# Semaphore threshold for the expert-bias matmul in the gate-transpose path (PE and ACT, batch loop and tail)

A Trainium2 kernel in raw Bass, reviewed for correctness before it was run.

## The reference

~~~python
import numpy as np
import jax
import jax.numpy as jnp
def _softmax(x, axis=-1):
    return jax.nn.softmax(x, axis=axis)
def _gelu(x):
    return jax.nn.gelu(x, approximate=True)
def _silu(x):
    return jax.nn.silu(x)
def _sigmoid(x):
    return jax.nn.sigmoid(x)
def _layernorm(x, axis=-1, eps=1e-05):
    m = jnp.mean(x, axis=axis, keepdims=True)
    v = jnp.var(x, axis=axis, keepdims=True)
    return (x - m) / jnp.sqrt(v + eps)
def _scatter_add(tgt, idx, src, axis=0):
    return tgt.at[idx].add(src)
def _segment_sum(src, seg, n):
    return jax.ops.segment_sum(src, seg, n)
kernel_name = 'mk_conv_attn_hybrid_d2_conv_nchw128_r2_78ef41'
def setup_inputs(seed: int=0):
    np.random.seed(seed)
    _w = jnp.asarray
    def _rec_inputs():
        import jax
        import jax.numpy as jnp
        _gk = jax.random.key(seed)
        x = -0.0005207 + 1.001 * jax.random.normal(jax.random.fold_in(_gk, 1), (4, 64, 32, 32), jnp.float32)
        return x
    x = _rec_inputs()
    def _L0_conv_setup():
        import jax, jax.numpy as jnp
        import numpy as np
        B, C, H, W = (4, 64, 32, 32)
        MEDIA_C = 32
        key = jax.random.key(seed)
        ks = jax.random.split(key, 5)
        return {'x': jax.random.normal(ks[0], (B, C, H, W), dtype=jnp.float32), 'wq': jax.random.normal(ks[1], (MEDIA_C, C), dtype=jnp.float32) * (1.0 / np.sqrt(C)), 'wk': jax.random.normal(ks[2], (MEDIA_C, C), dtype=jnp.float32) * (1.0 / np.sqrt(C)), 'wv': jax.random.normal(ks[3], (MEDIA_C, C), dtype=jnp.float32) * (1.0 / np.sqrt(C)), 'wo': jax.random.normal(ks[4], (C, MEDIA_C), dtype=jnp.float32) * (1.0 / np.sqrt(MEDIA_C))}
    _L0_conv_all = _L0_conv_setup()
    _L0_conv_in = {k: v for k, v in _L0_conv_all.items() if k in ('wq', 'wk', 'wv', 'wo')}
    del _L0_conv_all
    def _L1_attn_setup():
        import jax, jax.numpy as jnp
        import numpy as np
        key = jax.random.key(seed)
        inputs = jax.random.normal(key, (4, 2048, 64), dtype=jnp.float32)
        return {'inputs': inputs}
    _L1_attn_all = _L1_attn_setup()
    _L1_attn_in = {k: v for k, v in _L1_attn_all.items() if k in ()}
    del _L1_attn_all
    def _L1_ffn_setup():
        import jax, jax.numpy as jnp
        import numpy as np
        B, N, D, C, E, K = (8, 4096, 64, 64, 8, 2)
        key = jax.random.key(seed)
        k0, k1, k2 = jax.random.split(key, 3)
        x = jax.random.normal(k0, (B, N, D), dtype=jnp.float32)
        router_w = jax.random.normal(k1, (D, E), dtype=jnp.float32) * 0.05
        router_b = jnp.zeros((E,), dtype=jnp.float32)
        expert_w = jax.random.normal(k2, (E, D, C), dtype=jnp.float32) * (1.0 / np.sqrt(D))
        expert_b = jnp.zeros((E, C), dtype=jnp.float32)
        return {'x': x, 'router_w': router_w, 'router_b': router_b, 'expert_w': expert_w, 'expert_b': expert_b}
    _L1_ffn_all = _L1_ffn_setup()
    _L1_ffn_in = {k: v for k, v in _L1_ffn_all.items() if k in ('router_w', 'router_b', 'expert_w', 'expert_b')}
    del _L1_ffn_all
    return {'x': x, 'L0_conv_wq': _L0_conv_in['wq'], 'L0_conv_wk': _L0_conv_in['wk'], 'L0_conv_wv': _L0_conv_in['wv'], 'L0_conv_wo': _L0_conv_in['wo'], 'L1_ffn_router_w': _L1_ffn_in['router_w'], 'L1_ffn_router_b': _L1_ffn_in['router_b'], 'L1_ffn_expert_w': _L1_ffn_in['expert_w'], 'L1_ffn_expert_b': _L1_ffn_in['expert_b']}
def reference(x, L0_conv_wq, L0_conv_wk, L0_conv_wv, L0_conv_wo, L1_ffn_router_w, L1_ffn_router_b, L1_ffn_expert_w, L1_ffn_expert_b):
    import jax
    import jax.numpy as jnp
    def _L0_conv_ref(x, wq, wk, wv, wo):
        import jax, jax.numpy as jnp
        import numpy as np
        B, C, H, W = (4, 64, 32, 32)
        MEDIA_C = 32
        b, c, h, w = x.shape
        n = h * w
        xf = x.reshape(b, c, n)
        q = jnp.einsum('mc,bcn->bmn', wq, xf)
        k = jnp.einsum('mc,bcn->bmn', wk, xf)
        v = jnp.einsum('mc,bcn->bmn', wv, xf)
        att = jnp.einsum('bmi,bmj->bij', k, q)
        att = jax.nn.softmax(att, axis=2)
        agg = jnp.einsum('bij,bmj->bmi', att, v)
        out = x + jnp.einsum('cm,bmn->bcn', wo, agg).reshape(b, c, h, w)
        return out
    def _L1_attn_ref(inputs):
        import jax, jax.numpy as jnp
        import numpy as np
        scores = jnp.einsum('bqd,bkd->bqk', inputs, inputs)
        weights = jax.nn.softmax(scores, axis=-1)
        out = jnp.einsum('bqk,bkd->bqd', weights, inputs)
        return out
    def _L1_ffn_ref(x, router_w, router_b, expert_w, expert_b):
        import jax, jax.numpy as jnp
        import numpy as np
        B, N, D, C, E, K = (8, 4096, 64, 64, 8, 2)
        router_probs = jax.nn.softmax(x @ router_w + router_b, axis=-1)
        top_p, top_i = jax.lax.top_k(router_probs, K)
        top_p = top_p / jnp.sum(top_p, axis=-1, keepdims=True)
        expert_out = jnp.einsum('bnd,edc->bnec', x, expert_w) + expert_b
        gathered = jnp.take_along_axis(expert_out, top_i[..., None], axis=2)
        return jnp.einsum('bnk,bnkc->bnc', top_p, gathered)
    def _gn(v, G=32, eps=1e-05):
        B_, C_, H_, W_ = v.shape
        g = v.reshape(B_, G, C_ // G, H_, W_)
        m = jnp.mean(g, axis=(2, 3, 4), keepdims=True)
        s = jnp.var(g, axis=(2, 3, 4), keepdims=True)
        return ((g - m) / jnp.sqrt(s + eps)).reshape(v.shape)
    def _ln_c(v, eps=1e-06):
        m = jnp.mean(v, axis=1, keepdims=True)
        s = jnp.var(v, axis=1, keepdims=True)
        return (v - m) / jnp.sqrt(s + eps)
    def _ln_t(v, eps=1e-05):
        m = jnp.mean(v, axis=-1, keepdims=True)
        s = jnp.var(v, axis=-1, keepdims=True)
        return (v - m) / jnp.sqrt(s + eps)
    def _to_tokens(v):
        B_, C_, H_, W_ = v.shape
        return v.reshape(B_, C_, H_ * W_).transpose(0, 2, 1)
    def _from_tokens(t, like):
        B_, C_, H_, W_ = like.shape
        return t.transpose(0, 2, 1).reshape(B_, C_, H_, W_)
    x = _L0_conv_ref(x, L0_conv_wq, L0_conv_wk, L0_conv_wv, L0_conv_wo)
    t = _to_tokens(x)
    t = t + _L1_attn_ref(_ln_t(t))
    t = t + _L1_ffn_ref(_ln_t(t), L1_ffn_router_w, L1_ffn_router_b, L1_ffn_expert_w, L1_ffn_expert_b)
    x = _from_tokens(t, x)
    return x
_drawn_inputs = setup_inputs
def setup_inputs(seed=0):
    import zlib
    import numpy as np
    out = dict(_drawn_inputs(seed))
    spreads = {'L1_ffn_router_b': (0.0, 0.1), 'L1_ffn_expert_b': (0.0, 0.274)}
    factors = {}
    for name, (base, spread) in spreads.items():
        noise = np.random.default_rng([zlib.crc32(name.encode()), seed]).standard_normal(out[name].shape)
        drawn = base * np.exp(spread * noise) if base else spread * noise
        out[name] = jnp.asarray(drawn.astype(out[name].dtype))
    for name, factor in factors.items():
        out[name] = (out[name] * factor).astype(out[name].dtype)
    return out
~~~

## The kernel before

This version failed with a data race:

~~~text
RaceCondition: Single-core race (core 0)
READ(gate_t) without proper synchronization with prior op WRITE(gate_t) which is Activation instruction #52, but this READ is only synchronized with Activation instructions through #51.
Prior Instruction I-1059 : ACT Activation wait:S[ring_filled]>=R[Activation_tmp_1056] out=[dt.float32@gate_t_set:[[128, 64], [1, 128]]] in=[dt.float32@ring_set:[[3072, 64], [1, 128]], 0, 1, 0] func=ActivationFunctionType.Copy  update:S[gates_transposed]++1
Current Instruction I-734 :  PE Matmult wait:S[gates_transposed]>=R[PE_tmp_403] out=[dt.float32@acc2_set:[[512, 128], [1, 512]]] in=[dt.float32@eb_blk_set:[[512, 64], [1, 512]], dt.float32@gate_t_set:[[128, 64], [1, 128]]] start_tensor_calc=True stop_tensor_calc=True tile_size=(64, 128) tile_position=(0, 0)  update:S[expert_bias_summed]++1
~~~

Parts that the change does not touch are left out, as marked.

~~~python
from contextlib import ExitStack
import concourse.bass as bass
from concourse import mybir
ALU = mybir.AluOpType
ACT = mybir.ActivationFunctionType
AX = mybir.AxisListType
F32 = mybir.dt.float32
F32R = mybir.dt.float32r
F16 = mybir.dt.float16
P = 128
B, C, N, M, E = 4, 64, 1024, 32, 8
CHUNK = 512
T = N // P
EPS = 1e-5
ONE = M
ROW = 3 * M
SHIFT = float(C) / 2
LOWEST = -3.0e38
RING = 3
MX_AT = [[0], [1], [2, 3], [4], [5], [6], [7], []]
FIRST = ["w3", "wo", "q", "k", "vx"] + [f"mx{i}" for i in range(T)] + ["mrow"] + [f"st{j}" for j in range(T)] + ["po"]
BODY = ["q", "k", "vx", "uT"]
LAST = ["uT"]
# ... lines 24 to 34 left out
def build(nc, x, wq, wk, wv, wo, rw, rb, ew, eb, out):
    ctx = ExitStack()
    with ctx:
        def sb(name, shape, dt=F32):
            return ctx.enter_context(nc.sbuf_tensor(name, shape, dt))
        def sem(name):
            return ctx.enter_context(nc.semaphore(name))
# ... lines 42 to 110 left out
        ring = ctx.enter_context(nc.psum_tensor("ring", [P, RING, 2, CHUNK], F32))
        acc1 = ctx.enter_context(nc.psum_tensor("acc1", [P, CHUNK], F32))
        acc2 = ctx.enter_context(nc.psum_tensor("acc2", [P, CHUNK], F32))
# ... lines 114 to 163 left out
        s_gate = sem("gates_ready")
        s_gt = sem("gates_transposed")
        s_gb = sem("expert_bias_summed")
        s_gbs = sem("ybias_ready")
# ... lines 168 to 174 left out
        RELEASE = {"w3": (s_wts, 3, 3), "wo": (s_wblk, 2, 2), "q": (s_qks, 2, 1), "k": (s_qks, 2, 2), "vx": (s_vx, 2, 2),
                   "mrow": (s_mrow, 1, 1), "po": (s_po, 1, 1), "uT": (s_z, 2, 2), "oT": (s_oT, 1, 1),
                   "wT": (s_ws, 1, 1), "rt": (s_lg, 1, 1), "gT": (s_gt, 1, 2), "yT": (s_ob, 1, 2), "yT-": (s_ob, 1, 2)}
        RELEASE.update({f"mx{i}": (s_mx, T, i + 1) for i in range(T)})
        RELEASE.update({f"st{j}": (s_p1, T, j + 1) for j in range(T)})
        RELEASE.update({f"s{j}": (s_p2, T, j + 1) for j in range(T)})
        RELEASE.update({f"e{g}": (s_prod, T // 2, T // 2 + g + 1) for g in range(T // 2)})
        NEXT = {"q", "k", "vx", "mrow", "po"} | {f"mx{i}" for i in range(T)} | {f"st{j}" for j in range(T)}
# ... lines 183 to 201 left out
                self.n += 1
                instruction.then_inc(self.s, 1)
                self.engine.wait_ge(self.s, self.base + self.n)
            def end(self):
                assert self.n == self.per, (self.n, self.per)
        block = ctx.enter_context(nc.Block())
        @block.sync
        def _(sp):
            for h in range(2):
                sp.dma_start(xin[h * C:(h + 1) * C, 0, :], x[0].rearrange("c h w -> c (h w)")).then_inc(s_x[0], 16)
                for n, w in enumerate((wq, wk, wv)):
                    sp.dma_start(w3[n * M:(n + 1) * M, h, :], w).then_inc(s_w3, 16)
            sp.wait_ge(s_const, 1)
            for h in range(2):
                sp.dma_start(wo4[:, 2 * h, :], wo).then_inc(s_wol, 16)
            for b in range(1, B):
                for h in range(2):
                    sp.dma_start(xin[h * C:(h + 1) * C, b, :], x[b].rearrange("c h w -> c (h w)")).then_inc(s_x[b], 16)
            for h in range(2):
                sp.dma_start(e_in[h * C:(h + 1) * C, :, :], ew.rearrange("e d c -> d e c")).then_inc(s_ew, 16)
                sp.dma_start(r_in[h * C:(h + 1) * C, :], rw).then_inc(s_ew, 16)
            sp.dma_start(rb_all[:, :], rb.rearrange("(a e) -> a e", a=1).to_broadcast([P, E])).then_inc(s_ew, 16)
            for t in range(T):
                sp.dma_start(eb_in[t * E:(t + 1) * E, :], eb).then_inc(s_ew, 16)
            def store(b, image):
                sp.wait_ge(s_ob, b + 2)
                for h in range(2):
                    sp.dma_start(image[:, h * CHUNK:(h + 1) * CHUNK], ob[h * C:(h + 1) * C, :]).then_inc(s_out, 16)
                sp.wait_ge(s_out, 2 * 16 * (b + 1))
                sp.sem_inc(s_ob_free, 1)
            flat = out.rearrange("b c h w -> (b c) (h w)")
            sp.sem_inc(s_ob_free, 2)
            with sp.Fori(0, B - 1) as i:
                store(i, flat[bass.ds(i * C, C), :])
            store(B - 1, flat[(B - 1) * C:B * C, :])
        @block.gpsimd
        def _(pool):
            pool.memset(wo4[:, :, :], 0.0).then_inc(s_const, 1)
            pool.memset(ident[:, :], 0.0).then_inc(s_pool, 1)
            pool.wait_ge(s_pool, 1)
            pool.affine_select(out=ident[:, :], in_=ident[:, :], compare_op=ALU.not_equal, fill=1.0, base=0,
                               pattern=[[-1, P]], channel_multiplier=1).then_inc(s_const, 1)
            pool.memset(nmax[:, :, :].bitcast(F32), 0.0)
            pool.memset(val[:, :, M + 1:C], 0.0)
            pool.memset(val[:, :, ONE:ONE + 1], 1.0).then_inc(s_const, 1)
            pool.memset(wo_blk[:, :, :], 0.0).then_inc(s_const, 1)
            pool.memset(minus_half[:, :], -0.5)
            pool.memset(y[:, :, :], 0.0).then_inc(s_y, 1)
            pool.memset(gate[:, T:2 * T, :], 0.0)
            pool.memset(xin[:, B, :], 0.0)
            for e in range(E):
                last = pool.memset(ramp[:, :, e:e + 1], float(E - e))
            pool.memset(tile_mask[:, :], 1.0).then_inc(s_pool, 1)
            pool.wait_ge(s_pool, 2)
            pool.affine_select(out=tile_mask[:, :], in_=tile_mask[:, :], compare_op=ALU.is_ge, fill=0.0, base=0,
                               pattern=[[-E, T]], channel_multiplier=1).then_inc(s_pool, 1)
            pool.wait_ge(s_pool, 3)
            pool.affine_select(out=tile_mask[:, :], in_=tile_mask[:, :], compare_op=ALU.is_ge, fill=0.0, base=E - 1,
                               pattern=[[E, T]], channel_multiplier=-1).then_inc(s_const, 1)
            def rstd(b, s_ve, s_rs, sm):
                pool.wait_ge(s_ve, b + 1)
                pool.tensor_tensor(sm[:, 3, :], sm[:, 2, :], minus_half[:, :], ALU.pow).then_inc(s_rs, 1)
            def sum_experts(b, more):
                tree = Steps(pool, s_tree, 2 * (T // 2) + 1, b)
                for g in range(T // 2):
                    if g == 3 and more:
                        rstd(b + 1, s_ve1, s_rs1, sm1)
                    pool.wait_ge(s_prod, (T // 2) * (b + 1) + g + 1)
                    p = prod[:, g % 2]
                    pool.tensor_tensor(half[:, :, :, :], p[:, :, 0:4, :], p[:, :, 4:8, :], ALU.add).then_inc(s_half, 1)
                    pool.wait_ge(s_half, (T // 2) * b + g + 1)
                    tree.then(pool.tensor_tensor(quart[:, :, :, :], half[:, :, 0:2, :], half[:, :, 2:4, :], ALU.add))
                    tree.then(pool.tensor_tensor(ysum[:, 2 * g:2 * g + 2, :], quart[:, :, 0, :], quart[:, :, 1, :], ALU.add))
                tree.then(pool.tensor_tensor(yres[:, :, :], ysum[:, :, :], tok2[:, :, :], ALU.add))
                tree.end()
                pool.wait_ge(s_gbs, b + 1)
                pool.tensor_tensor(y[:, :, :], yres[:, :, :], ybias[:, :, :], ALU.add).then_inc(s_y, 1)
            rstd(0, s_ve1, s_rs1, sm1)
            with pool.Fori(0, B - 1) as i:
                rstd(i, s_ve2, s_rs2, sm2)
                sum_experts(i, True)
            rstd(B - 1, s_ve2, s_rs2, sm2)
            sum_experts(B - 1, False)
        @block.tensor
        def _(pe):
            def take(part, name, i):
                k, _, before = place(part, name, i)
                if before:
                    pe.wait_ge(*release(*before))
                return ring[:, k]
            def flat(buf):
                return buf.rearrange("p a n -> p (a n)")
            def project(part, i, b):
                for which, name in ((0, "q"), (1, "k")):
                    buf = take(part, name, i)
                    if which == 0:
                        pe.wait_ge(s_xs, b + 1)
                    for h in range(2):
                        rows = xst[:, h * CHUNK:(h + 1) * CHUNK]
                        pe.matmul(buf[0:ROW, h, :], w1[:, which].rearrange("p r m -> p (r m)"), rows, start=True, stop=False)
                        mm = pe.matmul(buf[0:ROW, h, :], w2[:, which].rearrange("p r m -> p (r m)"), rows, start=False, stop=True)
                    mm.then_inc(s_fill, 1)
                buf = take(part, "vx", i)
                for tile in range(T):
                    toks = xst[:, col(tile):col(tile) + P]
                    o = (tile % 4) * (M + C)
                    pe.matmul(buf[:, tile // 4, o:o + M + C], toks, vx1[:, :], start=True, stop=False)
                    mm = pe.matmul(buf[:, tile // 4, o:o + M + C], toks, vx2[:, :], start=False, stop=True)
                mm.then_inc(s_fill, 1)
            def max_scores(part, i, b, tile):
                buf = take(part, f"mx{tile}", i)
                if tile == 0:
                    pe.wait_ge(s_qks, 2 * (b + 1))
                for h in range(2):
                    mm = pe.matmul(buf[:, h, :], kst[0:ROW, col(tile):col(tile) + P], qst[0:ROW, h * CHUNK:(h + 1) * CHUNK],
                                   start=True, stop=True)
                mm.then_inc(s_fill, 1)
            def max_row(part, i, b):
                buf = take(part, "mrow", i)
                pe.wait_ge(s_nm, 2 * (b + 1))
                for tile in range(T):
                    c = col(tile)
                    mm = pe.matmul(flat(buf)[0:ROW + 2, c:c + P], nmax[:, tile, :], ident_r[:, :], start=True, stop=True)
                mm.then_inc(s_fill, 1)
            def scores1(part, i, b, j):
                buf = take(part, f"st{j}", i)
                if j == 0:
                    pe.wait_ge(s_mrow, b + 1)
                for h in range(2):
                    mm = pe.matmul(buf[:, h, :], qst[0:ROW + 2, col(j):col(j) + P], kst[0:ROW + 2, h * CHUNK:(h + 1) * CHUNK],
                                   start=True, stop=True)
                mm.then_inc(s_fill, 1)
            def weigh(acc, stationary, prob, j, s_p, s_sum, b):
                pe.wait_ge(s_p, T * b + j + 1)
                for h in range(2):
                    mm = pe.matmul(acc[h * C:(h + 1) * C, :], stationary[:, j, :], prob[:, j % 2, h * CHUNK:(h + 1) * CHUNK],
                                   start=(j == 0), stop=(j == T - 1))
                if j == T - 1:
                    mm.then_inc(s_sum, 1)
            def project_out(part, i, b):
                buf = take(part, "po", i)
                pe.wait_ge(s_agg, b + 1)
                for t in range(4):
                    o = (t % 2) * 2 * (C + 1)
                    mm = pe.matmul(buf[:, t // 2, o:o + 2 * (C + 1)], agg[:, t * P:(t + 1) * P],
                                   wo_blk[:, :, :].rearrange("p h c -> p (h c)"), start=True, stop=True)
                mm.then_inc(s_fill, 1)
            def u_transposed(part, i, b):
                buf = take(part, "uT", i)
                pe.wait_ge(s_u, b + 1)
                for which in range(2):
                    half_buf = buf[:, which, :].bitcast(F16)
                    for tile in range(T):
                        c = col(tile)
                        mm = pe.transpose(half_buf[:, c:c + P], uhl[:, tile, which:which + 2, :].rearrange("p a c -> p (a c)"),
                                          ident_h[:, :])
                mm.then_inc(s_fill, 1)
            def scores2(part, i, b, j):
                buf = take(part, f"s{j}", i)
                if j == 0:
                    pe.wait_ge(s_z, 2 * (b + 1))
                z = zst[:, col(j):col(j) + P]
                for h in range(2):
                    pe.matmul(buf[:, h, :], z, zst[:, h * CHUNK:(h + 1) * CHUNK], start=True, stop=False)
                    mm = pe.matmul(buf[:, h, :], z, zsw[:, h * CHUNK:(h + 1) * CHUNK], start=False, stop=True)
                mm.then_inc(s_fill, 1)
            y_flat = y[:, :, :].rearrange("p t c -> p (t c)")
            def back_transposed(part, i, name, src, s_src, value):
                buf = take(part, name, i)
                pe.wait_ge(s_src, value)
                for t in range(4):
                    mm = pe.transpose(buf[:, 0, t * P:(t + 1) * P], src[:, t * P:(t + 1) * P], ident[:, :])
                mm.then_inc(s_fill, 1)
            def w_transposed(part, i, b):
                buf = take(part, "wT", i)
                pe.wait_ge(s_w, b + 1)
                for tile in range(T):
                    c = col(tile)
                    mm = pe.transpose(flat(buf)[:, c:c + P], wdup[:, tile].rearrange("p a c -> p (a c)"), ident[:, :])
                mm.then_inc(s_fill, 1)
            def route(part, i, b):
                buf = take(part, "rt", i)
                pe.wait_ge(s_ws, b + 1)
                for tile in range(T):
                    toks = wst[:, col(tile):col(tile) + P]
                    pe.matmul(buf[:, 0, tile * E:(tile + 1) * E], toks, r1[:, :], start=True, stop=False)
                    mm = pe.matmul(buf[:, 0, tile * E:(tile + 1) * E], toks, r2[:, :], start=False, stop=True)
                mm.then_inc(s_fill, 1)
            def experts(part, i, b, g):
                buf = take(part, f"e{g}", i)
                for h in range(2):
                    toks = wst[:, col(2 * g + h):col(2 * g + h) + P]
                    pe.matmul(buf[:, h, :], toks, e1[:, :], start=True, stop=False)
                    mm = pe.matmul(buf[:, h, :], toks, e2[:, :], start=False, stop=True)
                mm.then_inc(s_fill, 1)
            def gates_transposed(part, i, b):
                buf = take(part, "gT", i)
                pe.wait_ge(s_gate, b + 1)
                pe.transpose(buf[:, 0, 0:P], gate[:, :, :].rearrange("p t e -> p (t e)"), ident[:, :]).then_inc(s_fill, 1)
            def expert_bias(b):
                pe.wait_ge(s_gt, b + 1)
                pe.matmul(acc2[:, :], gate_t[:, :], eb_blk[:, :, :].rearrange("p t c -> p (t c)"),
                          start=True, stop=True).then_inc(s_gb, 1)
            buf = take("first", "w3", 0)
            pe.wait_ge(s_const, 2)
            pe.wait_ge(s_w3, 6 * 16)
            pe.transpose(buf[:, 0, 0:ROW], w3[:, :, :].rearrange("p a c -> p (a c)"), ident[0:ROW, 0:ROW]).then_inc(s_fill, 1)
            buf = take("first", "wo", 0)
            pe.wait_ge(s_wol, 2 * 16)
            pe.transpose(buf[:, 0, 0:C], wo4[:, :, :].rearrange("p a m -> p (a m)"), ident[0:C, 0:C]).then_inc(s_fill, 1)
            pe.wait_ge(s_wts, 3)
            project("first", 0, 0)
            for tile in range(T):
                max_scores("first", 0, 0, tile)
            max_row("first", 0, 0)
            for j in range(T):
                scores1("first", 0, 0, j)
                if j:
                    weigh(acc1, val, prob1, j - 1, s_p1, s_av1, 0)
            weigh(acc1, val, prob1, T - 1, s_p1, s_av1, 0)
            pe.wait_ge(s_wblk, 2)
            project_out("first", 0, 0)
            pe.wait_ge(s_es, 3)
            for name in FIRST[-RING:]:
                pe.wait_ge(*release(name, "first", 0))
            with pe.Fori(0, B - 1) as i:
                project("body", i, i + 1)
                u_transposed("body", i, i)
                for j in range(T):
                    scores2("body", i, i, j)
                    if j:
                        weigh(acc2, u, prob2, j - 1, s_p2, s_av2, i)
                    for tile in MX_AT[j]:
                        max_scores("body", i, i + 1, tile)
                    if j == 3:
                        back_transposed("body", i, "yT-", y_flat, s_y, i + 1)
                max_row("body", i, i + 1)
                weigh(acc2, u, prob2, T - 1, s_p2, s_av2, i)
                for j in range(T):
                    scores1("body", i, i + 1, j)
                    if j:
                        weigh(acc1, val, prob1, j - 1, s_p1, s_av1, i + 1)
                    if j == 0:
                        back_transposed("body", i, "oT", att2, s_att2, i + 1)
                    if j == 3:
                        w_transposed("body", i, i)
                    if j == 5:
                        route("body", i, i)
                    if j == 6:
                        experts("body", i, i, 0)
                    if j == 7:
                        experts("body", i, i, 1)
                weigh(acc1, val, prob1, T - 1, s_p1, s_av1, i + 1)
                experts("body", i, i, 2)
                project_out("body", i, i + 1)
                gates_transposed("body", i, i)
                experts("body", i, i, 3)
                expert_bias(i)
            b = B - 1
            u_transposed("last", b, b)
            for j in range(T):
                scores2("last", b, b, j)
                if j:
                    weigh(acc2, u, prob2, j - 1, s_p2, s_av2, b)
                if j == 3:
                    back_transposed("last", b, "yT-", y_flat, s_y, b + 1)
            weigh(acc2, u, prob2, T - 1, s_p2, s_av2, b)
            back_transposed("last", b, "oT", att2, s_att2, b + 1)
            w_transposed("last", b, b)
            route("last", b, b)
            experts("last", b, b, 0)
            gates_transposed("last", b, b)
            experts("last", b, b, 1)
            expert_bias(b)
            experts("last", b, b, 2)
            experts("last", b, b, 3)
            back_transposed("last", b, "yT", y_flat, s_y, b + 2)
        @block.scalar
        def _(act):
            def filled(part, name, i):
                k, n, _ = place(part, name, i)
                act.wait_ge(s_fill, n + 1)
                return ring[:, k]
            def flat(buf):
                return buf.rearrange("p a n -> p (a n)")
            def round_x(slot):
                act.activation(xst[:, :], slot, ACT.Copy).then_inc(s_xr, 1)
            def round_qk(part, i):
                act.activation(qst[0:ROW, :], flat(filled(part, "q", i))[0:ROW, :], ACT.Copy).then_inc(s_qkr, 1)
                act.activation(kst[0:ROW, :], flat(filled(part, "k", i))[0:ROW, :], ACT.Copy).then_inc(s_qkr, 1)
            def values(part, i, b):
                buf = filled(part, "vx", i)
                b4 = buf[:, :, 0:4 * (M + C)].rearrange("p a (t c) -> p a t c", c=M + C)
                act.activation(val[:, :, 0:M].rearrange("p (a t) c -> p a t c", a=2), b4[:, :, :, 0:M],
                               ACT.Copy).then_inc(s_vx, 1)
                act.wait_ge(s_tk1, b)
                act.activation(xt[:, :, :].rearrange("p (a t) c -> p a t c", a=2), b4[:, :, :, M:M + C],
                               ACT.Copy).then_inc(s_vx, 1)
            def max_row(part, i):
                buf = filled(part, "mrow", i)
                act.activation(kst[ROW:ROW + 2, :], flat(buf)[ROW:ROW + 2, :], ACT.Copy).then_inc(s_mrow, 1)
            def exp1(part, i, j):
                act.activation(prob1[:, j % 2, :], flat(filled(part, f"st{j}", i)), ACT.Exp).then_inc(s_p1, 1)
            def exp2(part, i, j):
                act.activation(prob2[:, j % 2, :], flat(filled(part, f"s{j}", i)), ACT.Exp, bias=shift[:, :],
                               accum_out=rsum2[:, j:j + 1]).then_inc(s_p2, 1)
            def copy_sums(dst, src, s_sum, b, s_ready):
                act.wait_ge(s_sum, b + 1)
                act.activation(dst, src, ACT.Copy).then_inc(s_ready, 1)
            def stack_swapped(part, i):
                buf = filled(part, "uT", i)
                act.activation(zsw[:, :], buf[:, 1, :].bitcast(F16), ACT.Copy).then_inc(s_z, 1)
            def round_w(part, i):
                act.activation(wst[:, :], flat(filled(part, "wT", i)), ACT.Copy).then_inc(s_wr, 1)
            def gap_exp(b):
                act.wait_ge(s_gap, b + 1)
                act.activation(gm[:, 5, :], gm[:, 4, :], ACT.Exp).then_inc(s_eg, 1)
            def copy_gates(part, i):
                buf = filled(part, "gT", i)
                act.activation(gate_t[:, :], buf[0:T * E, 0, 0:P], ACT.Copy).then_inc(s_gt, 1)
            def result(part, name, i, image):
                buf = filled(part, name, i)
                act.wait_ge(s_ob_free, image + 1)
                act.activation(ob[:, :], buf[:, 0, :], ACT.Copy).then_inc(s_ob, 1)
            act.wait_ge(s_x[0], 32)
            act.wait_ge(s_const, 2)
            round_x(xin[:, 0, :])
            buf = filled("first", "w3", 0)
            for r in range(3):
                act.activation(w1[:, :, r, :], buf[:, 0, 0:2 * M].rearrange("p (a m) -> p a m", a=2), ACT.Copy).then_inc(s_wr1, 1)
            act.activation(vx1[:, 0:M], buf[:, 0, 2 * M:3 * M], ACT.Copy).then_inc(s_wr1, 1)
            round_qk("first", 0)
            values("first", 0, 0)
            act.wait_ge(s_x[1], 32)
            round_x(xin[:, 1, :])
            act.wait_ge(s_ew, (5 + T) * 16)
            act.activation(e1[:, :], e_in[:, :, :].rearrange("p e c -> p (e c)"), ACT.Copy).then_inc(s_er, 1)
            act.activation(r1[:, :], r_in[:, :], ACT.Copy).then_inc(s_er, 1)
            act.activation(gate_t[:, :], ident[0:T * E, :], ACT.Copy).then_inc(s_gt, 1)
            max_row("first", 0)
            for j in range(T):
                exp1("first", 0, j)
            copy_sums(agg[:, :], acc1[:, :], s_av1, 0, s_agg)
            for b in range(2, B):
                act.wait_ge(s_x[b], 32)
            with act.Fori(0, B - 1) as i:
                round_qk("body", i)
                values("body", i, i + 1)
                stack_swapped("body", i)
                for j in range(T):
                    exp2("body", i, j)
                    if j == 4:
                        result("body", "yT-", i, i)
                    if j == 5:
                        round_x(xin[:, bass.ds(i + 2, 1), :].rearrange("p a n -> p (a n)"))
                max_row("body", i)
                copy_sums(att2[:, :], acc2[:, :], s_av2, i, s_att2)
                for j in range(T):
                    exp1("body", i, j)
                    if j == 3:
                        round_w("body", i)
                    if j == 6:
                        gap_exp(i)
                copy_sums(agg[:, :], acc1[:, :], s_av1, i + 1, s_agg)
                copy_gates("body", i)
                copy_sums(ybias[:, :, :].rearrange("p t c -> p (t c)"), acc2[:, :], s_gb, i, s_gbs)
            b = B - 1
            stack_swapped("last", b)
            for j in range(T):
                exp2("last", b, j)
                if j == 4:
                    result("last", "yT-", b, b)
            copy_sums(att2[:, :], acc2[:, :], s_av2, b, s_att2)
            round_w("last", b)
            gap_exp(b)
            copy_gates("last", b)
            copy_sums(ybias[:, :, :].rearrange("p t c -> p (t c)"), acc2[:, :], s_gb, b, s_gbs)
            result("last", "yT", b, b + 1)
        @block.vector
        def _(dve):
            def filled(part, name, i):
                k, n, _ = place(part, name, i)
                dve.wait_ge(s_fill, n + 1)
                return ring[:, k]
            def flat(buf):
                return buf.rearrange("p a n -> p (a n)")
            def wide(a, n):
                return a.unsqueeze(2).to_broadcast([P, T, n])
            def split_x(b, slot):
                dve.wait_ge(s_xr, b + 1)
                lo = xst[C:P, :]
                dve.tensor_tensor(lo, slot, lo.bitcast(F32), ALU.subtract).then_inc(s_xs, 1)
            def split_q(part, i, b):
                buf = filled(part, "q", i)
                dve.wait_ge(s_qkr, 2 * b + 1)
                lo = qst[M:2 * M, :]
                dve.tensor_tensor(lo, flat(buf)[M:2 * M, :], lo.bitcast(F32), ALU.subtract).then_inc(s_qks, 1)
            def split_k(part, i, b):
                buf = filled(part, "k", i)
                dve.wait_ge(s_qkr, 2 * b + 2)
                lo = kst[2 * M:3 * M, :]
# ... lines 603 to 776 left out
_INS = ["x", "L0_conv_wq", "L0_conv_wk", "L0_conv_wv", "L0_conv_wo", "L1_ffn_router_w", "L1_ffn_router_b",
        "L1_ffn_expert_w", "L1_ffn_expert_b"]
def kernel(**inputs):
# ... lines 780 to 785 left out
    for name in _INS:
        a = _np.ascontiguousarray(inputs[name])
        arrays[f"in_{name}"] = a
        args.append(nc.dram_tensor(f"in_{name}", a.shape, _mybir.dt.from_np(a.dtype), kind="ExternalInput").ap())
    shape = inputs["x"].shape
    args.append(nc.dram_tensor("out_0", shape, _mybir.dt.float32, kind="ExternalOutput").ap())
# ... lines 792 to 794 left out
~~~

## The change

The expert bias of each batch is one PE matmul of the transposed gates `gate_t` with the block-diagonal bias `eb_blk`, written to `acc2` and copied by ACT into `ybias` for the Pool sum. `gates_transposed` is raised once in the prologue, by an ACT copy into `gate_t`, and once more per batch by `copy_gates`. The edit sets the threshold in `expert_bias` so that batch b's matmul starts after batch b's copy, in line with the offset of 2 that `RELEASE["gT"]` already uses.

~~~diff
--- before.py
+++ after.py
@@ -398,9 +398,9 @@
                 buf = take(part, "gT", i)
                 pe.wait_ge(s_gate, b + 1)
                 pe.transpose(buf[:, 0, 0:P], gate[:, :, :].rearrange("p t e -> p (t e)"), ident[:, :]).then_inc(s_fill, 1)
             def expert_bias(b):
-                pe.wait_ge(s_gt, b + 1)
+                pe.wait_ge(s_gt, b + 2)
                 pe.matmul(acc2[:, :], gate_t[:, :], eb_blk[:, :, :].rearrange("p t c -> p (t c)"),
                           start=True, stop=True).then_inc(s_gb, 1)
             buf = take("first", "w3", 0)
             pe.wait_ge(s_const, 2)
~~~

## The check

The check is the build for the chip, then a run in the instruction-level simulator with its race detector on. The run must end, and the outputs must be finite and agree with the reference within bounds. The ways it can end:

A. it passes
B. a data race: two accesses to the same memory (SBUF, PSUM or DRAM) that nothing orders, a PSUM bank conflict among them
C. a semaphore race: a wait that different increments can meet, or an increment or clear that is not ordered with a wait and can change what the wait sees
D. deadlock or hang: instructions wait on each other for ever, whether the build finds the cycle, the simulator stops, or the run times out
E. NaN or inf turns up in an output or on the way
F. wrong values: finite, but they differ from the reference by more than the check allows
G. a read of memory that was never written or still holds another tile's data, or an access out of bounds
H. the build refuses the kernel: no space, an operand or instruction that the hardware rules do not allow, or a check of the builder such as low-precision accumulation
I. the chip stops the program with an error

## The review, before the run

**The semaphore count.** ACT alone raises `s_gt`. The prologue line `act.activation(gate_t[:, :], ident[0:T * E, :], ACT.Copy).then_inc(s_gt, 1)` makes it 1. `copy_gates` then makes it 2, 3 and 4 in the three body trips and 5 in the tail. After batch b's copy the value is b + 2.

The old wait of b + 1 was met by the prologue at b = 0. The report agrees. Counting ACT instructions gives 23 in the prologue, then 27 up to `gap_exp`, then the `agg` copy at #51 and `copy_gates` at #52.

The new thresholds are 2, 3, 4 and 5, each reached by exactly the needed copy. The last is attainable, because 1 + 3 + 1 = 5. With one producer engine and no clear, no other increment can meet the wait.

**Ring release for gT.** `"gT": (s_gt, 1, 2)` fits the same counting. In the body, `k` takes the slot that `gT` held one trip earlier. The value implied for trip 0 is 1, which the prologue supplies. The body fills 39 buffers, a multiple of `RING` = 3, so slots repeat from trip to trip.

**Hang through the stronger wait.** PE fills `gT` before `experts(..., 3)` and `expert_bias(i)`. `project_out` has already waited for `s_agg`, so ACT's next instruction is `copy_gates`. That needs only the `gT` fill PE has issued. ACT then waits for `s_gb`, which PE raises next. There is no cycle.

In the tail, ACT runs `round_w`, `gap_exp`, `copy_gates`, and all of their inputs come before `expert_bias(b)` on PE. `e3` there reuses `gT`'s slot and waits for 5, which arrives.

**gate_t overwritten.** Before batch b+1's `copy_gates`, ACT has passed `copy_sums(ybias..., s_gb, b, ...)`, which waits for batch b's matmul. Safe.

**acc2.** The `att2` copy precedes `copy_gates` on ACT, and PE waits for `s_att2` in `back_transposed(... "oT" ...)`, so the bias matmul cannot overwrite unread sums. The next trip's `weigh(acc2, ...)` waits for `s_p2` from an `exp2` that ACT issues after the `ybias` copy. That orders both the bytes and the bank.

**ybias and y.** Pool reads `ybias` after `pool.wait_ge(s_gbs, b + 1)`. ACT's next write to it follows `result(... "yT-" ...)`, whose fill PE raises only after `s_y` shows the earlier Pool add. The same chain keeps Pool from overwriting `y` during its transpose. `s_y` starts at 1 from the memset, so the waits i + 1 and the final b + 2 = 5 are met.

**Output buffer.** `s_ob_free` starts at 2. Image 4 needs 5, which is 2 plus stores 0 to 2. Store b waits for `s_ob` at b + 2, which skips the dummy image 0.

**Load counts.** `s_ew` collects 4 + 1 + 8 = 13 DMAs, equal to `5 + T`. `s_w3` collects six.

**Shapes and values.** `gate_t` is [64, 128] and the right side is [64, 512], so the output fills one bank. The two selects on `tile_mask` keep rows E·t to E·t + E − 1, the block pattern needed. `gate[:, T:2 * T, :]` is zeroed, so the 128-wide transpose reads no unwritten memory. The arithmetic is unchanged, and the matmul now gets the right batch's gates.

**Least trusted place.** The earlier run stopped in trip 0, so later trips and the tail are not shown to work. Most of the DVE code is not visible, including the reuse of `gate`, `tok2` and `prod`, the raises of `s_prod`, and the build of `eb_blk`. `gate` for the next batch looks covered, since DVE must wait for ring fills that PE issues after the transpose. `s_prod` appears to be raised by T/2 beforehand, and both Pool and `RELEASE` count that way.

Chances: A 80%, B 7%, C 1%, D 4%, E 1%, F 5%, G 1%, H 1%, I 0%.

Forecast: A

## The result

The version passed the check.

## Why

**What the old threshold allowed.** ACT alone raises `s_gt` in the code printed. The prologue line `act.activation(gate_t[:, :], ident[0:T * E, :], ACT.Copy).then_inc(s_gt, 1)` brings it to 1 before any batch. `copy_gates` then brings it to 2, 3 and 4 in the three body trips and to 5 in the tail. The old `pe.wait_ge(s_gt, b + 1)` was therefore always one copy behind: for b = 0 the prologue alone met it.

The earlier run decides this. ACT issues 23 activations in the prologue. In the first body trip 27 more run up to the last `exp1`, which follows `gap_exp`; the `agg` copy is #51 and `copy_gates` is #52. The report names #52 as the unsynchronised write and says PE was synchronised only "through #51". PE had that much from `pe.wait_ge(s_agg, b + 1)` in `project_out`, not from `s_gt`. The wrong numbers that the old wait could have given were not run.

**The new threshold.** `pe.wait_ge(s_gt, b + 2)` asks for 2, 3, 4 and 5, each first reached by the copy of the same batch. It matches `"gT": (s_gt, 1, 2)`, which already counted the prologue increment. Without that prologue copy, batch b's copy would bring only b + 1. PE would then stop in the first trip, at this wait at the latest, and already at the fill of `k` if that waits for 1 as the review reads it. That hang was not run.

**No cycle from the stronger wait.** In PE's code order the transpose in `gates_transposed` comes before `expert_bias`. In ACT's order `copy_gates` comes before the `ybias` copy that waits for `s_gb`. PE waits for a copy whose input it has already issued, and ACT waits for the matmul only after making that copy. Swapping ACT's two lines would close a cycle: ACT would wait for the matmul, and the matmul for the copy behind it. This was not run.

**Reuse of `gate_t`.** ACT passes the `s_gb` wait in `copy_sums(ybias[...], acc2[:, :], s_gb, i, s_gbs)` before the next batch's `copy_gates`. The matmul has therefore read the old gates.

**Reuse of `acc2`.** The bank holds the attention sums, then the bias product. PE waits for `s_att2` in `back_transposed("body", i, "oT", att2, s_att2, i + 1)` before the bias matmul overwrites the sums. The next trip's first `weigh(acc2, ...)` waits for `s_p2` from an `exp2` that ACT issues after the `ybias` copy.

**Reuse of `ybias` and `y`.** Pool reads `ybias` only after `pool.wait_ge(s_gbs, b + 1)`. ACT's next `ybias` write follows `result("body", "yT-", i, i)`, whose fill waits for `s_y` and so for Pool's previous add. `s_y` goes from 1 to 5, which the last `back_transposed` needs as `b + 2`.

**What is not settled.** The passing run covers every trip and the tail in the simulator, but it does not show how close any order is to failing. Most of the DVE code and the bodies of `place` and `release` are left out, so the reuse of `gate` and `prod` is shown only by the pass. The cost of the longer PE wait was not measured.

## On a chip

The Trainium skill's page "ScalarE: Activation LUTs" says that `Exp` comes from generated cubic tables with a budget of 400 ULP, and this kernel uses it for both softmaxes and for the gate gap. Nothing shown says how the router's top-2 choice responds to errors of that size, and no chip run is shown.

## The review in hindsight

The review forecast a pass, and the version passed. The deciding step was the count of `s_gt`: "The prologue line ... makes it 1. `copy_gates` then makes it 2, 3 and 4 in the three body trips and 5 in the tail." It then checked the count against the tool's own numbers by placing the `agg` copy at #51 and `copy_gates` at #52. Its "27 up to `gap_exp`" in fact runs to the last `exp1`, one activation past `gap_exp`; the totals are right. That tied the reported race to the off-by-one threshold.

It also asked the right second question of a stronger wait, whether the value can be reached. It answered with "1 + 3 + 1 = 5" and with the order of fill, copy and matmul on the two engines.

Its least trusted place, the DVE code and the later trips, was a fair reserve: the earlier run had stopped in the first body trip, and those lines are left out. The review speaks of the old wait only at b = 0. The same lag of one copy held in every later batch, which it could have stated, but the conclusion does not depend on it.

## What to carry to other kernels

When a prologue raises a semaphore once before the loop, list every increment by value, and check that each waiter's threshold counts the extra increment and names the increment that this waiter needs. When a race is fixed by raising a threshold, check that the last value asked for is reached, and that the producer does not wait for the consumer before its increment. The instruction number that a race report gives after "through" can be counted out in the engine's code, which helps to show which wait really held and which was met too early.
